# A change to a kernel

A Trainium2 kernel in raw Bass. Each change is traced through the code before it is run; then its result is given, and at the end why.

## The inputs

From the reference program:

~~~python
kernel_name = 'mk_sandwich_d1_jaxref_r8_9686e9'
~~~

The reference program's inputs, by name, type and shape:

~~~text
L0_attn_x: float32 [16, 512, 128]
L0_attn_norm_w: float32 [128]
L0_attn_norm_b: float32 [128]
L0_attn_in_proj_w: float32 [128, 512]
L0_attn_conv_w: float32 [256, 4]
L0_attn_conv_b: float32 [256]
L0_attn_x_proj_w: float32 [256, 160]
L0_attn_dt_proj_w: float32 [128, 256]
L0_attn_dt_proj_b: float32 [256]
L0_attn_A_log: float32 [256, 16]
L0_attn_D_param: float32 [256]
L0_attn_out_proj_w: float32 [256, 128]
L0_ffn_router_weight: float32 [16, 128]
L0_ffn_router_bias: float32 [16]
L0_ffn_gate_proj_bias: float32 [16, 256]
L0_ffn_up_proj_bias: float32 [16, 256]
L0_ffn_down_proj_bias: float32 [16, 128]
L0_ffn_gate_proj_blocks: uint8 [16, 256, 64]
L0_ffn_gate_proj_scales: uint8 [16, 256, 4]
L0_ffn_up_proj_blocks: uint8 [16, 256, 64]
L0_ffn_up_proj_scales: uint8 [16, 256, 4]
L0_ffn_down_proj_blocks: uint8 [16, 128, 128]
L0_ffn_down_proj_scales: uint8 [16, 128, 8]
~~~

## The kernel

This version passes the check below. Parts that the changes do not touch are left out, as marked.

~~~python
# ... lines 1 to 3 stand in the diff
F32, BF16, I32, U32, U8 = (mybir.dt.float32, mybir.dt.bfloat16, mybir.dt.int32,
                           mybir.dt.uint32, mybir.dt.uint8)
F8 = mybir.dt.float8e4
ALU = mybir.AluOpType
ACT = mybir.ActivationFunctionType
AX = mybir.AxisListType
P = 128
NB, L, DM = 16, 512, 128
DI, NS, TAPS = 256, 16, 4
HALF = DI // P
JT = L // P
TOKENS = NB * L
NE, FI, TOPK = 16, 256, 4
FH = FI // P
EPS = 1e-5
GATE_MAX, SIG_SCALE = 7.0, 1.702
TILE = 256
REGION = TOKENS + TILE
NT = TOKENS * TOPK // TILE + NE
ROW = 3 * DM + 4
ID, WEIGHT = 3 * DM // 2, 3 * DM // 2 + 1
NO_TOKEN = 1 << 20
CHUNKS, CW = 12, 1024
def build(nc, x, norm_w, norm_b, in_w, conv_w, conv_b, xp_w, dt_w, dt_b, a_log, d_par, out_w,
          rt_w, rt_b, g_bias, u_bias, d_bias, g_blk, g_scl, u_blk, u_scl, d_blk, d_scl, out):
    rows_d = nc.dram_tensor("expert_rows", ((NE + 1) * REGION, ROW // 2), U32).ap()
    yk_d = nc.dram_tensor("expert_out", (TOKENS * TOPK, DM), F32).ap()
    x1_d = nc.dram_tensor("x_mid", (NB, L, DM), F32).ap()
    with ExitStack() as ctx:
        def sb(name, shape, dt=F32):
            return ctx.enter_context(nc.sbuf_tensor(name, shape, dt))
        keep = dict(
            ident=sb("ident", [P, P]), identb=sb("identb", [P, P], BF16),
            w_all=sb("w_all", [P, CHUNKS * CW], BF16),
            bg=sb("bg", [P, NE * FH]), bu=sb("bu", [P, NE * FH]),
            wx=sb("wx", [P, 2 * DI]), wc=sb("wc", [P, TAPS, DI]),
            xpw=sb("xpw", [P, HALF, P + 2 * NS]), xpw3=sb("xpw3", [P, HALF, 3, 2 * NS]),
            dtw=sb("dtw", [P, DI]), ow=sb("ow", [P, HALF, DM]), a_neg=sb("a_neg", [P, HALF, NS]),
            nw=sb("nw", [P, 1]), nbias=sb("nbias", [P, 1]), cb=sb("cb", [P, HALF]),
            dtb=sb("dtb", [P, HALF]), dpar=sb("dpar", [P, HALF]), rtw=sb("rtw", [P, NE]),
            rtb=sb("rtb", [P, NE]), sel=sb("sel", [96, 2 * NS, P], BF16),
            tri=sb("tri", [P, P], BF16), onesb=sb("onesb", [P, P], BF16),
            eps_col=sb("eps_col", [P, 1]), one_col=sb("one_col", [P, 1]), dg=sb("dg", [P, HALF, P]),
            tab_e=sb("tab_e", [1, NT], I32), tab_r=sb("tab_r", [1, NT], I32),
            hs_wd=sb("hs_wd", [P, 4 * HALF * L]),
            cs_bd=sb("cs_bd", [P, 4 * L]),
            base=sb("base", [P, NE]), ebase=sb("ebase", [P, NE]), iota_e=sb("iota_e", [P, NE]),
        )
        setup_phase(nc, keep, g_blk, g_scl, u_blk, u_scl, d_blk, d_scl, g_bias, u_bias, norm_w,
                    norm_b, in_w, conv_w, conv_b, xp_w, dt_w, dt_b, a_log, d_par, out_w, rt_w,
# ... lines 54 to 57 left out
def setup_phase(nc, keep, g_blk, g_scl, u_blk, u_scl, d_blk, d_scl, g_bias, u_bias, norm_w,
                norm_b, in_w, conv_w, conv_b, xp_w, dt_w, dt_b, a_log, d_par, out_w, rt_w, rt_b):
    ident, identb, w_all = keep["ident"], keep["identb"], keep["w_all"]
    with ExitStack() as ctx:
        def sb(name, shape, dt=F32):
            return ctx.enter_context(nc.sbuf_tensor(name, shape, dt))
        def sem(name):
            return ctx.enter_context(nc.semaphore(name))
# ... lines 66 to 75 left out
        loaded, loaded_g, loaded_u, loaded_d, made, link, quant, turned, stored = (
            sem(n) for n in ("loaded", "loaded_g", "loaded_u", "loaded_d", "made", "link",
                             "quant", "turned", "stored"))
        w_in, a_exp, sel_made = sem("w_in"), sem("a_exp"), sem("sel_made")
# ... lines 80 to 83 left out
        def _(sp):
            for m, (blk, scl, done) in enumerate(((g_blk, g_scl, loaded_g),
                                                  (u_blk, u_scl, loaded_u))):
                for h in range(FH):
                    dst = codes_w[:, m * CB:(m + 1) * CB].rearrange(
                        "p (e h c) -> p e h c", e=NE, h=FH)[:, :, h, :]
                    sp.dma_start(dst, blk[:, h * P:(h + 1) * P, :].rearrange("e p c -> p e c")
                                 ).then_inc(done, 16)
                    dst = scl_w[:, m * 32:(m + 1) * 32].rearrange(
                        "p (e h c) -> p e h c", e=NE, h=FH)[:, :, h, :]
                    sp.dma_start(dst, scl[:, h * P:(h + 1) * P, :].rearrange("e p c -> p e c"),
                                 allow_slow_non_contiguous=True).then_inc(done, 16)
# ... lines 96 to 99 left out
            for dst, src in ((keep["bg"], g_bias), (keep["bu"], u_bias)):
                for h in range(FH):
                    sp.dma_start(dst[:].rearrange("p (e h) -> p e h", h=FH)[:, :, h:h + 1],
# ... lines 103 to 122 left out
        def _(pool):
# ... lines 124 to 133 left out
            nc.gpsimd.tensor_scalar(keep["ebase"][:], keep["iota_e"][:], float(REGION), None,
                                    ALU.mult).then_inc(made, 1)
# ... lines 136 to 143 left out
            for part in range(3):
                pool.wait_ge(sel_made, 2 + part)
                nc.gpsimd.affine_select(out=sel[:], in_=sel[:], compare_op=ALU.not_equal,
                                        fill=1.0, base=-32 * part, pattern=[[-1, 2 * NS], [0, P]],
                                        channel_multiplier=1).then_inc(sel_made, 1)
            nc.gpsimd.affine_select(out=tri[:], in_=tri[:], compare_op=ALU.is_ge, fill=1.0,
                                    base=0, pattern=[[-1, P]], channel_multiplier=1)
        @block.vector
        def _(dve):
            words = [loaded_g, loaded_u, loaded_d]
            W = 4 * CB // 4
            steps = 0
            def step(ins):
                ins.then_inc(link, 1)
            for m in range(3):
                dve.wait_ge(words[m], 16 * LOADS[m])
                w = codes_w[:, m * W:(m + 1) * W]
                lo, hi = (t[:].bitcast(U32)[:, m * W:(m + 1) * W] for t in (lo8, hi8))
                if m:
                    dve.wait_ge(link, steps)
                tmp = [part[:, i, 0:W] for i in range(4)]
                step(nc.vector.tensor_scalar(tmp[0], w, 0x07070707, 2, ALU.bitwise_and,
                                             ALU.logical_shift_left))
                step(nc.vector.tensor_scalar(tmp[1], w, 0x08080808, 4, ALU.bitwise_and,
                                             ALU.logical_shift_left))
                step(nc.vector.tensor_scalar(tmp[2], w, 2, 0x1c1c1c1c, ALU.logical_shift_right,
                                             ALU.bitwise_and))
                step(nc.vector.tensor_scalar(tmp[3], w, 0x80808080, None, ALU.bitwise_and))
                sc = scl32[:, m * 128:(m + 1) * 128]
                step(nc.vector.tensor_copy(sc, scl8[:, m * 128:(m + 1) * 128]))
                dve.wait_ge(link, steps + 4)
                step(nc.vector.tensor_tensor(lo, tmp[0], tmp[1], ALU.bitwise_or))
                step(nc.vector.tensor_tensor(hi, tmp[2], tmp[3], ALU.bitwise_or))
                dve.wait_ge(link, steps + 5)
                step(nc.vector.tensor_scalar(sc, sc, 23, None, ALU.logical_shift_left))
                steps += 8
                dve.wait_ge(link, steps)
                for c in range(4 * m, 4 * m + 4):
                    u = c % 2
                    if c >= 2:
                        dve.wait_ge(turned, c - 1)
                    pair = wq[:, u, :].rearrange("p (b k t) -> p b k t", k=16, t=2)
                    scale = scl32[:, c * 32:(c + 1) * 32].bitcast(F32).rearrange(
                        "p (b o) -> p b o", o=1).to_broadcast([P, 32, 16])
                    for t, src in enumerate((lo8, hi8)):
                        last = nc.vector.tensor_tensor(
                            pair[:, :, :, t],
                            src[:, c * CB:(c + 1) * CB].bitcast(F8).rearrange(
                                "p (b k) -> p b k", k=16), scale, ALU.mult)
# ... lines 193 to 198 stand in the diff
                                        ALU.mult)
            for h in range(HALF):
                nc.vector.tensor_copy(
                    keep["xpw3"][:, h],
                    keep["xpw"][:, h:h + 1, P:].to_broadcast([P, 3, 2 * NS]))
            dve.wait_ge(made, 3)
            for h in range(HALF):
                nc.vector.tensor_scalar(keep["dg"][:, h], ident[:], keep["dpar"][:, h:h + 1],
                                        None, ALU.mult)
            dve.wait_ge(a_exp, 1)
            nc.vector.tensor_scalar(keep["a_neg"][:], keep["a_neg"][:], -1.0, None, ALU.mult)
        @block.tensor
        def _(pe):
            pe.wait_ge(made, 3)
            for c in range(CHUNKS):
                u = c % 2
                pe.wait_ge(quant, c + 1)
                if c >= 2:
                    pe.wait_ge(stored, c - 1)
                for t in range(CW // P):
                    last = nc.tensor.transpose(wps[u][:, t * P:(t + 1) * P],
                                               wq[:, u, t * P:(t + 1) * P], identb[:])
                last.then_inc(turned, 1)
        @block.scalar
        def _(act):
            for c in range(CHUNKS):
                act.wait_ge(turned, c + 1)
                nc.scalar.activation(w_all[:, c * CW:(c + 1) * CW], wps[c % 2][:], ACT.Copy,
                                     scale=64.0).then_inc(stored, 1)
            act.wait_ge(w_in, NW * 16)
            nc.scalar.activation(keep["a_neg"][:], keep["a_neg"][:], ACT.Exp).then_inc(a_exp, 1)
def mamba_phase(nc, keep, x, d_bias, rows_d, x1_d):
    ident, identb = keep["ident"], keep["identb"]
    base, iota_e = keep["base"], keep["iota_e"]
    RING = 4
    AHEAD = 2
    LAG = 3
    with ExitStack() as ctx:
        def sb(name, shape, dt=F32):
            return ctx.enter_context(nc.sbuf_tensor(name, shape, dt))
        def bank(name):
            return ctx.enter_context(nc.psum_tensor(name, [P, 512], F32))
        def sem(name):
            return ctx.enter_context(nc.semaphore(name))
        wx, wc, xpw, xpw3, dtw, ow, a_neg, nw, nbias, cb, dtb, dg, rtw, rtb = (
            keep[n] for n in ("wx", "wc", "xpw", "xpw3", "dtw", "ow", "a_neg", "nw", "nbias",
                              "cb", "dtb", "dg", "rtw", "rtb"))
        sel, tri, onesb, eps_col, one_col = (keep[n] for n in ("sel", "tri", "onesb", "eps_col",
                                                               "one_col"))
# ... lines 248 to 257 left out
        xa = sb("xa", [P, JT, DM])
# ... lines 259 to 263 left out
        hn = sb("hn", [P, JT, DM])
# ... lines 265 to 272 left out
        dA = sb("dA", [P, RING, HALF * L])
        dBu = sb("dBu", [P, 2, HALF * L])
        cs = keep["cs_bd"][:].rearrange("p (r l) -> p r l", r=RING)
        hs = keep["hs_wd"][:].rearrange("p (r l) -> p r l", r=RING)
        hc = sb("hc", [P, RING, HALF * L])
        xb = sb("xb", [P, JT, DM])
        y2 = sb("y2", [P, HALF * L])
        o = sb("o", [P, JT, DM])
# ... lines 281 to 285 left out
        x1s = sb("x1s", [P, JT, DM])
        xn = sb("xn", [P, JT, DM])
        xnT = sb("xnT", [P, L])
        rest = sb("rest", [P, JT, DM])
# ... lines 290 to 305 left out
        spans = dict(cmp=NT * NE, ti=NT, ef=NT, valid=NT, rowf=NT, cnt=NE, cnti=NE, ntile=NE,
# ... lines 307 to 316 left out
        bdf, bdr = hc_free[0:96, 0:NE * DM], hc_free[0:96, NE * DM:2 * NE * DM]
        bdm = az[:].bitcast(BF16)[0:96, :]
        bds = keep["cs_bd"][:].bitcast(BF16)[0:96, 0:NE * DM]
# ... lines 320 to 331 left out
        S = {n: sem(n) for n in names}
# ... lines 333 to 343 left out
        def early(b, k):
            return isinstance(b, int) and b < k
# ... lines 346 to 352 left out
        def _(sp):
            def load_x(b, dst, done):
                sp.dma_start(dst[:], x[bass.ds(b, 1)].rearrange("a (j p) c -> p (a j) c", p=P)
                             ).then_inc(S[done], 16)
            def store_x1(b):
                sp.wait_ge(S["x1_ready"], b + 1)
                sp.dma_start(x1_d[bass.ds(b, 1)].rearrange("a (j p) c -> p (a j) c", p=P), x1s[:]
# ... lines 360 to 374 left out
            sp.dma_start(bdf, d_bias.rearrange("(o e) h -> o (e h)", o=1).to_broadcast(
                [96, NE * DM])).then_inc(S["bd_in"], 16)
            sp.wait_ge(S["pad_made"], 2)
            sp.wait_ge(S["end_ready"], 1)
            with sp.Fori(0, NE) as e:
                end = sp.value_load(endi[0:1, bass.ds(e, 1)], min_val=0,
                                    max_val=NE * REGION - TILE)
                sp.dma_start(rows_d[bass.ds(end, TILE), :].rearrange("(p s) c -> p s c", s=2),
                             pad.bitcast(U32)).then_inc(S["padded"], 16)
            sp.dma_start(rows_d[NE * REGION:NE * REGION + TILE, :].rearrange(
# ... lines 385 to 388 left out
        def _(act):
            def exp_ln_tables():
                nc.scalar.preload_act_table_set("natural_log_exp_and_others")
            def pre_r1(b, p):
                act.wait_ge(S["var_ready"], b + 1)
                nc.scalar.activation(lnv[:], mv[:, p, :, 1], ACT.Ln, bias=eps_col[:]
                                     ).then_inc(S["rs_act"], 1)
                act.wait_ge(S["rs_act"], 2 * b + 1)
                nc.scalar.activation(r1[:, p], lnv[:], ACT.Exp, scale=-0.5
                                     ).then_inc(S["r1_ready"], 1)
            def pre_r2(b, p):
                act.wait_ge(S["q_ready"], b + 1)
                nc.scalar.activation(lnv[:], qv[:], ACT.Ln, bias=eps_col[:]
                                     ).then_inc(S["rs_act"], 1)
                act.wait_ge(S["rs_act"], 2 * b + 2)
                nc.scalar.activation(r2[:], lnv[:], ACT.Exp, scale=-0.5
                                     ).then_inc(S["r2_ready"], 1)
            def normal(dst, src, r, mr, done):
                for j in range(JT):
                    last = nc.scalar.activation(dst[:, j, :], src[:, j, :], ACT.Identity,
                                                scale=r[:, j:j + 1], bias=mr[:, j:j + 1])
                last.then_inc(done, 1)
# ... lines 411 to 420 left out
            def pre_hT(b, p):
                act.wait_ge(S["hT_ps"], b + 1)
                nc.scalar.activation(hT[:, TAPS - 1:], pP[:], ACT.Identity, scale=nw[:],
                                     bias=nbias[:]).then_inc(S["hT_ready"], 1)
            def pre_xs(b, p, h):
# ... lines 426 to 428 left out
                nc.scalar.activation(lin[:, 0, h], pP[:], ACT.Identity,
                                     bias=cb[:, h:h + 1]).then_inc(S["xs_ready"], 1)
            def pre_res(b, p, h):
                act.wait_ge(S["res_ps"], 2 * b + h + 1)
                nc.scalar.activation(lin[:, 1, h], pP[:], ACT.Copy
                                     ).then_inc(S["sres_ready"], 1)
            def pre_silu(b, p):
# ... lines 436 to 439 left out
                nc.scalar.activation(xsr[:, p], lin[:], ACT.Silu).then_inc(S["silu_ready"], 1)
                exp_ln_tables()
            def pre_dr(b, p):
                act.wait_ge(S["dr_ps"], b + 1)
                nc.scalar.activation(dr[:], pP[:], ACT.Copy).then_inc(S["dr_ready"], 1)
            def pre_z(b, p, h):
# ... lines 446 to 448 left out
                nc.scalar.activation(zt[:, h * L:(h + 1) * L], pP[:], ACT.Identity,
                                     bias=dtb[:, h:h + 1]).then_inc(S["z_ready"], 1)
            def pre_bc(b, p):
# ... lines 452 to 454 left out
                nc.scalar.activation(bcf[:], pP[0:96, :], ACT.Copy)
                nc.scalar.activation(bcs[:, p], pP[0:96, :], ACT.Copy
# ... lines 457 to 460 left out
            def pre_softplus_exp(b, p):
                act.wait_ge(S["pre_act"], 2 * b + 1)
                nc.scalar.activation(az[:], az[:], ACT.Exp, scale=-1.0
                                     ).then_inc(S["pre_act"], 1)
            def pre_softplus_ln(b, p):
                act.wait_ge(S["pre_act"], 2 * b + 2)
                nc.scalar.activation(az[:], az[:], ACT.Ln, bias=one_col[:]
                                     ).then_inc(S["ln_ready"], 1)
            def decay(b, p, n):
# ... lines 470 to 472 left out
                if not early(g, RING):
                    act.wait_ge(S["h_done"], g - RING + 1)
                buf = dA[:, n % RING]
                nc.scalar.activation(buf[:, 0:L], delta[:, p, 0:L], ACT.Exp,
                                     scale=a_neg[:, 0, n:n + 1])
                nc.scalar.activation(buf[:, L + 1:], delta[:, p, L + 1:], ACT.Exp,
                                     scale=a_neg[:, 1, n:n + 1]).then_inc(S["da_ready"], 1)
            def copy_c(b, p, n):
                g = b * NS + n
                act.wait_ge(S["c_ps"], g + 1)
                if not early(g, RING):
                    act.wait_ge(S["hc_ready"], g - RING + 1)
                nc.scalar.activation(cs[:, n % RING], pC[n % 2][:], ACT.Copy
                                     ).then_inc(S["cs_ready"], 1)
            def post_rstd(b, ready, v, l, r, done, k):
                act.wait_ge(ready, b + 1)
                nc.scalar.activation(l[:], v[:, :, 1], ACT.Ln, bias=eps_col[:]
                                     ).then_inc(S["post_act"], 1)
                act.wait_ge(S["post_act"], POST_ACT * b + k)
                nc.scalar.activation(r[:], l[:], ACT.Exp, scale=-0.5).then_inc(done, 1)
            def post_xnT(b, p):
                act.wait_ge(S["xnT_ps"], b + 1)
                nc.scalar.activation(xnT[:], pQ[:], ACT.Copy).then_inc(S["xnT_ready"], 1)
            def post_hi(b, p):
# ... lines 497 to 499 left out
                nc.scalar.activation(rows[:, p, :, 0:DM], xn[:], ACT.Copy
                                     ).then_inc(S["rhi_ready"], 1)
            def post_rank(b):
# ... lines 503 to 505 left out
                nc.scalar.activation(rk[:], pQ[:, 0:(JT + 1) * NE], ACT.Copy
                                     ).then_inc(S["rk_done"], 1)
            def post_mid(b, p):
                act.wait_ge(S["rr_ready"], b + 1)
                nc.scalar.activation(rows[:, p, :, DM:2 * DM], rest[:], ACT.Copy
# ... lines 511 to 588 left out
            nc.scalar.activation(keep["hs_wd"][:], keep["w_all"][:, 8 * CW:], ACT.Copy)
            act.wait_ge(S["bd_in"], 16)
            nc.scalar.activation(bds, bdf, ACT.Copy).then_inc(S["bdh_ready"], 1)
        @block.gpsimd
        def _(pool):
            def scaled_state(b, n):
# ... lines 595 to 597 left out
                if not early(g, RING):
                    pool.wait_ge(S["hc_used"], g - RING + 1)
                nc.gpsimd.tensor_tensor(
                    hc[:, n % RING].rearrange("p (h l) -> p h l", h=HALF),
                    hs[:, n % RING].rearrange("p (h l) -> p h l", h=HALF),
                    cs[:, n % RING].rearrange("p (o l) -> p o l", o=1).to_broadcast([P, HALF, L]),
                    ALU.mult).then_inc(S["hc_ready"], 1)
            def scatter(b, p, k, j):
                words = rows[:].bitcast(U32)[:, p]
                if j == 0:
                    if k == 0:
                        pool.wait_ge(S["rows_ready"], b + 1)
                        pool.wait_ge(S["slots_ready"], b + 1)
                        pool.sem_inc(S["passed"], 1)
                        nc.gpsimd.tensor_copy(words[:, :, ID], idb[:]).then_inc(S["meta"], 1)
                    else:
                        pool.wait_ge(S["sc_done"], b * 256 + 64 * k)
                        pool.sem_inc(S["passed"], 1)
                        nc.gpsimd.tensor_scalar(words[:, :, ID], words[:, :, ID], 1, None,
                                                ALU.add).then_inc(S["meta"], 1)
                    nc.gpsimd.tensor_copy(words[:, :, WEIGHT].bitcast(F32), wts[:, p, :, k]
                                          ).then_inc(S["meta"], 1)
                    pool.wait_ge(S["meta"], b * META + 2 * k + 2)
                    pool.sem_inc(S["passed"], 1)
                    if k == TOPK - 1:
                        nc.gpsimd.tensor_scalar(idb[:], idb[:], TOPK * L, None, ALU.add
                                                ).then_inc(S["meta"], 1)
                c = j * TOPK + k
                nc.gpsimd.indirect_dma_start(
                    rows_d, bass.IndirectOffsetOnAxis(ap=slu[:, p, c:c + 1], axis=0),
# ... lines 628 to 646 left out
            nc.gpsimd.iota(T["ti"], [[1, NT]], base=0, channel_multiplier=0,
# ... lines 648 to 654 left out
        def _(dve):
            def stats(src, sts, chain, at):
# ... lines 657 to 659 left out
                dve.sem_inc(S["passed"], 1)
            def aggregate(m, sts, done):
                for j in range(JT):
                    last = nc.vector.bn_aggr(m[:, j, :], sts[:, j, :])
                last.then_inc(done, 1)
            def normal(dst, src, m, r, last_sem):
                for j in range(JT):
                    last = nc.vector.tensor_scalar(dst[:, j, :], src[:, j, :], m[:, j, 0:1],
                                                   r[:, j:j + 1], ALU.subtract, ALU.mult)
# ... lines 669 to 675 left out
            def pre_q(b, p):
                dve.wait_ge(S["r1_ready"], b + 1)
                nc.vector.tensor_tensor(qv[:], mv[:, p, :, 1], r1[:, p], ALU.mult
                                        ).then_inc(S["pre"], 1)
                dve.wait_ge(S["pre"], b * PRE + 5)
                nc.vector.tensor_tensor(qv[:], qv[:], r1[:, p], ALU.mult
                                        ).then_inc(S["q_ready"], 1)
            def pre_norm(b, p):
# ... lines 684 to 686 left out
                nc.vector.tensor_tensor(r12[:], r1[:, p], r2[:], ALU.mult
                                        ).then_inc(S["pre"], 1)
                dve.wait_ge(S["pre"], b * PRE + 6)
                nc.vector.scalar_tensor_tensor(m12[:], mv[:, p, :, 0], -1.0, r12[:], ALU.mult,
                                               ALU.mult).then_inc(S["m12_ready"], 1)
# ... lines 692 to 701 left out
            def pre_delta(b, p):
                dve.wait_ge(S["ln_ready"], b + 1)
                nc.vector.scalar_tensor_tensor(delta[:, p], zt[:], 0.0, az[:], ALU.max, ALU.add
                                               ).then_inc(S["delta_ready"], 1)
                dve.wait_ge(S["delta_ready"], b + 1)
                nc.vector.tensor_tensor(du[:, p].rearrange("p h l -> p (h l)"), delta[:, p],
                                        xs[:, p].rearrange("p h l -> p (h l)"), ALU.mult
                                        ).then_inc(S["du_ready"], 1)
            def drive(b, p, n):
# ... lines 711 to 716 left out
                nc.vector.tensor_tensor(
                    dBu[:, n % 2].rearrange("p (h l) -> p h l", h=HALF), du[:, p],
                    pB[n % 2][:].rearrange("p (o l) -> p o l", o=1).to_broadcast([P, HALF, L]),
                    ALU.mult).then_inc(S["dbu_ready"], 1)
            def scan(b, n):
# ... lines 722 to 724 left out
                if not early(g, RING):
                    dve.wait_ge(S["hc_ready"], g - RING + 1)
                nc.vector.tensor_tensor_scan(hs[:, n % RING], dA[:, n % RING], dBu[:, n % 2],
                                             0.0, ALU.mult, ALU.add).then_inc(S["h_done"], 1)
# ... lines 729 to 733 left out
            def post_y(b, p):
# ... lines 735 to 737 left out
                nc.vector.tensor_tensor(y2[:], sres[:, p].rearrange("p h l -> p (h l)"), pY[:],
                                        ALU.mult).then_inc(S["y3_ready"], 1)
            def post_o(b):
                dve.wait_ge(S["skip_ready"], b + 1)
                dve.wait_ge(S["op_ps"], b + 1)
                nc.vector.tensor_tensor(o[:].rearrange("p j c -> p (j c)"),
                                        o[:].rearrange("p j c -> p (j c)"), pQ[:], ALU.add
# ... lines 745 to 748 left out
            def post_x1(b):
# ... lines 750 to 755 left out
                nc.vector.tensor_tensor(x1s[:], o[:], xb[:], ALU.add
# ... lines 757 to 760 left out
            def post_xn(b):
                dve.wait_ge(S["xr_ready"], b + 1)
                nc.vector.scalar_tensor_tensor(m3[:], mv3[:, :, 0], -1.0, rr3[:], ALU.mult,
                                               ALU.mult).then_inc(S["m3_ready"], 1)
            def post_rest(b, p):
                dve.wait_ge(S["rhi_ready"], b + 1)
                nc.vector.tensor_tensor(rest[:], xn[:], rows[:, p, :, 0:DM], ALU.subtract
                                        ).then_inc(S["rr_ready"], 1)
            def post_lo(b, p):
                dve.wait_ge(S["rmid_ready"], b + 1)
                nc.vector.tensor_tensor(rows[:, p, :, 2 * DM:3 * DM], rest[:],
                                        rows[:, p, :, DM:2 * DM], ALU.subtract
                                        ).then_inc(S["rows_ready"], 1)
            def post_top(b):
                dve.wait_ge(S["lg_ps"], b + 1)
                nc.vector.tensor_tensor(
                    lg[:], pQ[:, 0:JT * NE].rearrange("p (j e) -> p j e", e=NE),
                    rtb[:].rearrange("p (o e) -> p o e", o=1).to_broadcast([P, JT, NE]),
                    ALU.add).then_inc(S["lg_done"], 1)
                dve.wait_ge(S["lg_done"], b + 1)
                dve.sem_inc(S["passed"], 1)
# ... lines 782 to 785 left out
                dve.sem_inc(S["passed"], 1)
# ... lines 787 to 802 left out
                with nc.allow_low_precision(reason="sums of at most one 1: exact in bf16"):
                    for j in range(JT):
                        last = nc.vector.tensor_reduce(picked[:, j],
                                                       hot[:, j].rearrange("p k e -> p e k"),
                                                       AX.X, ALU.add)
                last.then_inc(S["m_ready"], 1)
            def post_slots(b, p):
                dve.wait_ge(S["ex_ready"], b + 1)
                nc.vector.tensor_reduce(sm[:], ex[:], AX.X, ALU.add).then_inc(S["post"], 1)
# ... lines 812 to 816 left out
                nc.vector.tensor_tensor(
                    wts[:, p], ex[:],
                    rc[:].rearrange("p (j o) -> p j o", o=1).to_broadcast([P, JT, TOPK]),
                    ALU.mult)
                dve.wait_ge(S["rk_done"], b + 1)
                nc.vector.tensor_tensor(
                    pos[:], rk[:, 0:JT * NE].rearrange("p (j e) -> p j e", e=NE),
                    base[:].rearrange("p (o e) -> p o e", o=1).to_broadcast([P, JT, NE]),
                    ALU.add).then_inc(S["post"], 1)
                dve.wait_ge(S["post"], b * POST + 16)
                nc.vector.tensor_tensor(base[:], base[:], rk[:, JT * NE:], ALU.add)
                for j in range(JT):
                    last = nc.vector.tensor_tensor(
                        hp[:, j], hot[:, j],
                        pos[:, j:j + 1].to_broadcast([P, TOPK, NE]), ALU.mult)
                last.then_inc(S["post"], 1)
                dve.wait_ge(S["post"], b * POST + 17)
                nc.vector.tensor_reduce(slf[:], hp[:].rearrange("p j k e -> p (j k) e"), AX.X,
                                        ALU.add).then_inc(S["post"], 1)
# ... lines 836 to 899 left out
            chain(nc.vector.tensor_scalar(cnti, T["cnt"], float(TILE - 1), None, ALU.add))
            chain(nc.vector.tensor_scalar(cnti, cnti, 8, None, ALU.logical_shift_right))
            chain(nc.vector.tensor_copy(T["ntile"], cnti))
            chain(nc.vector.tensor_tensor_scan(T["cum"], T["ones_e"], T["ntile"], 0.0, ALU.mult,
                                               ALU.add))
            chain(nc.vector.tensor_tensor(T["first"], T["cum"], T["ntile"], ALU.subtract))
            chain(nc.vector.scalar_tensor_tensor(T["first"], T["first"], -float(TILE),
                                                 keep["ebase"][0:1, :], ALU.mult, ALU.add))
            wide = [1, NT, NE]
# ... lines 909 to 912 left out
            chain(nc.vector.tensor_reduce(T["ef"], cmp, AX.X, ALU.add))
# ... lines 914 to 918 left out
            chain(nc.vector.tensor_tensor(
                cmp, cmp, T["first"].rearrange("p (o e) -> p o e", o=1).to_broadcast(wide),
                ALU.mult))
            chain(nc.vector.tensor_reduce(T["rowf"], cmp, AX.X, ALU.add))
            chain(nc.vector.tensor_scalar(T["ti"], T["ti"], float(TILE), -float(NE * REGION),
                                          ALU.mult, ALU.add))
            chain(nc.vector.tensor_tensor(T["ti"], T["ti"], T["valid"], ALU.mult))
            chain(nc.vector.scalar_tensor_tensor(T["rowf"], T["rowf"], float(NE * REGION), T["ti"],
                                                 ALU.add, ALU.add))
            chain(nc.vector.tensor_scalar(keep["tab_e"][:], T["ef"], float(NE - 1), None, ALU.min))
# ... lines 929 to 937 left out
        def _(pe):
# ... lines 939 to 998 left out
            def gather_state(b, n, h):
# ... lines 1000 to 1004 left out
                last = mm(pY[:, h * L:(h + 1) * L], ident[:], hc[:, n % RING, h * L:(h + 1) * L],
# ... lines 1006 to 1010 left out
            def post_out(b):
# ... lines 1012 to 1014 left out
                for j in range(JT):
                    for h in range(HALF):
                        last = mm(pQ[:, j * DM:(j + 1) * DM],
# ... lines 1018 to 1073 left out
                elif post and slot == 14:
                    post_rank(b - 1)
            def batch(b, p):
                pre, post = not late(b, 1), not early(b, 1)
                for n in range(NS):
                    second = following(b, p, n, 2)
                    if second:
                        spread_b(*second)
                    if n >= LAG:
                        first_of(b, p, n, pre, post)
                    before = (b, n - LAG) if n >= LAG else (b - 1, NS + n - LAG)
                    if n >= LAG or post:
                        gather_state(*before, 0)
                    if second:
                        spread_c(*second)
                    if n in (13, 14):
                        add_direct(p, n - 13)
                    if n >= LAG or post:
                        gather_state(*before, 1)
                    if n < LAG:
                        first_of(b, p, n, pre, post)
                    second_of(b, p, n, pre, post)
            pe.wait_ge(S["w_pool"], 3)
            for slot in range(NS):
                first_of(-1, 1, slot, True, False)
                second_of(-1, 1, slot, True, False)
            spread_b(0, 0, 0)
            spread_b(0, 0, 1)
            spread_c(0, 0, 0)
            spread_c(0, 0, 1)
            schedule(pe, batch)
            for n in range(NS - LAG, NS):
                for h in range(HALF):
                    gather_state(NB - 1, n, h)
            for slot in range(NS):
                first_of(NB, 0, slot, False, True)
                second_of(NB, 0, slot, False, True)
def expert_phase(nc, keep, rows_d, yk_d):
    identb, w_all, wd32 = keep["identb"], keep["w_all"], keep["hs_wd"]
    bds = keep["cs_bd"][:].bitcast(BF16)[0:96, 0:NE * DM]
    tab_e, tab_r = keep["tab_e"], keep["tab_r"]
    RING = 8
    LEAD, LAG = 2, 2
    with ExitStack() as ctx:
        def sb(name, shape, dt=F32):
            return ctx.enter_context(nc.sbuf_tensor(name, shape, dt))
        def bank(name, dt=F32):
            return ctx.enter_context(nc.psum_tensor(name, [P, 2048 // (4 if dt == F32 else 2)],
                                                    dt))
        def sem(name):
# ... lines 1124 to 1130 stand in the diff
        yo = sb("yo", [P, 4, 2, DM])
        pick = sb("pick", [96, P], BF16)
        pX = [bank(f"pX{i}", BF16) for i in range(2)]
        pG = [bank(f"pG{i}") for i in range(2)]
        pU = [bank(f"pU{i}") for i in range(2)]
# ... lines 1136 to 1144 stand in the diff
        def schedule(eng, tile):
            for t in range(RING):
                tile(t, t)
            with eng.Fori(1, NT // RING - 1) as i:
                for u in range(RING):
                    tile(i * RING + u, u)
            for t in range(NT - RING, NT):
                tile(t, t % RING)
        def early(t, k):
            return isinstance(t, int) and t < k
        def late(t, k):
            return isinstance(t, int) and t >= NT - k
        def scattered(t, u):
            if isinstance(t, int):
                return 32 * (t // 4 + 1)
            return (t - u) * 8 + (u // 4) * 32 + 32
        @block.sync
        def _(sp):
            def tile(t, u):
                row = sp.value_load(tab_r[0:1, bass.ds(t, 1)], min_val=0, max_val=NE * REGION)
                if not early(t, RING):
                    sp.wait_ge(y_out[u % 4], scattered(t - RING, u))
                sp.dma_start(xr[:].bitcast(U32)[:, u], rows_d[bass.ds(row, TILE), :].rearrange(
                    "(p s) c -> p s c", s=2)).then_inc(rows_in[u], 16)
            schedule(sp, tile)
        @block.gpsimd
        def _(pool):
            nc.gpsimd.memset(pick[:], 0.0).then_inc(pick_made, 1)
            for part in range(3):
                pool.wait_ge(pick_made, part + 1)
                nc.gpsimd.affine_select(out=pick[:], in_=pick[:], compare_op=ALU.not_equal,
# ... lines 1176 to 1185 stand in the diff
                        yo[:, u % 4, sx, :], None, bounds_check=TOKENS * TOPK - 1,
                        oob_is_err=False).then_inc(y_out[u % 4], 16)
            schedule(pool, tile)
            for q in range(4):
                pool.wait_ge(y_out[q], 8 * NT)
        @block.scalar
        def _(act):
            def evac_x(t, u):
                act.wait_ge(xT_ps, t + 1)
                if not early(t, 4):
                    act.wait_ge(u_ps, t - 3)
                nc.scalar.activation(xT[:, u % 4], pX[u % 2][:, 0:3 * TILE], ACT.Copy
                                     ).then_inc(xT_ready, 1)
            def evac_y(t, u):
                act.wait_ge(o_ps, t + 1)
# ... lines 1201 to 1220 stand in the diff
                evac_x(t, t)
            schedule(act, tile)
            for t in range(NT - LAG, NT):
# ... lines 1224 to 1244 stand in the diff
                        ut[:, q, h * TILE:(h + 1) * TILE], pU[q][:, h * TILE:(h + 1) * TILE],
                        keep["bu"][:, bass.ds(e * FH + h, 1)], GATE_MAX + 1.0, ALU.add, ALU.min)
# ... lines 1247 to 1268 stand in the diff
            def turn(t, u):
                turns = 16 * (t // RING + 1) if isinstance(t, int) else (t - u) * (
                    16 // RING) + 16
                pe.wait_ge(rows_in[u], turns)
                if not early(t, 2):
                    pe.wait_ge(xT_ready, t - 1)
                for part in range(3):
                    for sx in range(2):
                        at = (part * 2 + sx) * P
                        last = nc.tensor.transpose(pX[u % 2][:, at:at + P],
                                                   xr[:, u, sx, part * DM:(part + 1) * DM],
                                                   identb[:])
                last.then_inc(xT_ps, 1)
            def expert_of(t):
                return pe.value_load(tab_e[0:1, bass.ds(t, 1)], min_val=0, max_val=NE - 1)
            held = {}
# ... lines 1285 to 1291 stand in the diff
                    for h in range(FH):
                        for part in range(3):
                            last = mm(ps[q][:, h * TILE:(h + 1) * TILE],
                                      w_all[:, bass.ds(m * 4 * CW + (e * FH + h) * P, P)],
                                      xT[:, u % 4, part * TILE:(part + 1) * TILE],
                                      start=(part == 0), stop=(part == 2))
                    last.then_inc(done, 1)
# ... lines 1299 to 1305 stand in the diff
                    mm(dst, pick[:], bds[:, bass.ds(e * DM, DM)], start=True, stop=False)
                    for h in range(FH):
                        last = mm(dst, it[:, q, h * TILE + sx * P:h * TILE + (sx + 1) * P],
                                  wd32[:, bass.ds((e * FH + h) * DM, DM)], start=False,
                                  stop=(h == FH - 1))
                last.then_inc(o_ps, 1)
            def tile(t, u):
                held[u] = expert_of(t)
                if u < LAG and not early(t, LAG):
                    held[u - LAG] = expert_of(t - LAG)
                gate_up(t, u, held[u])
                if not early(t, LAG):
                    down(t - LAG, u % 2, held[u - LAG])
                if not late(t, LEAD):
                    turn(t + LEAD, (u + LEAD) % RING)
            for t in range(LEAD):
                turn(t, t)
            pe.wait_ge(pick_made, 4)
            schedule(pe, tile)
            for t in range(NT - LAG, NT):
                down(t, t % 2, expert_of(t))
def combine_phase(nc, keep, yk_d, x1_d, out):
    with ExitStack() as ctx:
        def sb(name, shape, dt=F32):
            return ctx.enter_context(nc.sbuf_tensor(name, shape, dt))
        def sem(name):
            return ctx.enter_context(nc.semaphore(name))
        SETS = 4
        yk = sb("yk", [P, SETS, JT, TOPK, DM])
        xm = sb("xm", [P, SETS, JT, DM])
        pair = sb("pair", [P, 2, JT, 2, DM])
        mo = sb("mo", [P, 2, JT, DM])
        res = sb("res", [P, 2, JT, DM])
        st = sb("stc", [P, 2, JT, 6])
        mv = sb("mvc", [P, 2, JT, 2])
        lnv, rr = sb("lnvc", [P, 2, JT]), sb("rrc", [P, 2, JT])
        eps = sb("epsc", [P, 1])
        yk_in = [sem(f"yk_in{q}") for q in range(SETS)]
        xm_in = [sem(f"xm_in{q}") for q in range(SETS)]
        stored = [sem(f"cstored{q}") for q in range(2)]
        eps_made, pair_ready, mo_ready, st_ready, v_ready, l_ready, r_ready, n_ready = (
            sem(n) for n in ("eps_made", "pair_ready", "mo_ready", "st_ready", "cv_ready",
                             "cl_ready", "cr_ready", "cn_ready"))
        res_ready, passed2 = sem("res_ready"), sem("passed2")
        block = ctx.enter_context(nc.Block())
        def schedule(eng, step):
            for c in range(SETS):
                step(c, c)
            with eng.Fori(1, NB // SETS) as i:
                for u in range(SETS):
                    step(i * SETS + u, u)
        def early(c, k):
            return isinstance(c, int) and c < k
# ... lines 1359 to 1362 left out
        def _(sp):
            def step(c, u):
                if not early(c, SETS):
                    sp.wait_ge(pair_ready, c - SETS + 1)
                sp.dma_start(yk[:, u].rearrange("p j k c -> p j (k c)"),
                             yk_d[bass.ds(c * L * TOPK, L * TOPK), :].rearrange(
# ... lines 1369 to 1371 left out
                sp.dma_start(xm[:, u], x1_d[bass.ds(c, 1)].rearrange(
# ... lines 1373 to 1375 left out
        def _(pool):
            nc.gpsimd.memset(eps[:], EPS).then_inc(eps_made, 1)
            def step(c, u):
# ... lines 1379 to 1381 left out
                pool.sem_inc(passed2, 1)
                nc.gpsimd.tensor_tensor(pair[:, u % 2], yk[:, u, :, 0:2], yk[:, u, :, 2:4],
                                        ALU.add).then_inc(pair_ready, 1)
            schedule(pool, step)
        @block.scalar
        def _(act):
            def step(c, u):
                q = u % 2
                act.wait_ge(v_ready, c + 1)
                nc.scalar.activation(lnv[:, q], mv[:, q, :, 1], ACT.Ln, bias=eps[:]
                                     ).then_inc(l_ready, 1)
                act.wait_ge(l_ready, c + 1)
                nc.scalar.activation(rr[:, q], lnv[:, q], ACT.Exp, scale=-0.5
                                     ).then_inc(r_ready, 1)
                act.wait_ge(res_ready, c + 1)
                act.dma_start(out[bass.ds(c, 1)].rearrange("a (j p) c -> p (a j) c", p=P),
# ... lines 1398 to 1404 left out
        def _(dve):
            def total(c, u):
# ... lines 1407 to 1410 left out
                nc.vector.tensor_tensor(mo[:, q], pair[:, q, :, 0], pair[:, q, :, 1], ALU.add
# ... lines 1412 to 1417 left out
                dve.sem_inc(passed2, 1)
# ... lines 1419 to 1421 left out
            def finish(c, u):
                q = u % 2
                dve.wait_ge(r_ready, c + 1)
                for j in range(JT):
                    last = nc.vector.tensor_scalar(mo[:, q, j], mo[:, q, j], mv[:, q, j, 0:1],
                                                   rr[:, q, j:j + 1], ALU.subtract, ALU.mult)
# ... lines 1428 to 1432 left out
                nc.vector.tensor_tensor(res[:, q], mo[:, q], xm[:, u], ALU.add
# ... lines 1434 to 1447 left out
_OUTS = [((NB, L, DM), 'float32')]
def kernel(**inputs):
    import numpy as _np
    import concourse.bacc as _bacc
    from concourse import mybir as _mybir
    from concourse.bass_utils import run_bass_kernel_spmd as _run
# ... lines 1454 to 1462 left out
    for i, (shape, dtype) in enumerate(_OUTS):
# ... lines 1464 to 1468 left out
~~~

## The check

Each version is built for the chip and then run in the instruction-level simulator with its race detector on. The run must end, and the outputs must be finite and agree with the reference within bounds. A version can fail by a data race, a semaphore race, a deadlock, NaN or inf, wrong values, a read of memory that it has not written, or a refusal by the build. The simulator fills memory that was never written with NaN and refuses most reads of bytes that still belong to an earlier tile.

## Change 1, to the kernel above

~~~diff
--- before.py
+++ after.py
@@ -1,3 +1,4 @@
+import math
 from contextlib import ExitStack
 import concourse.bass as bass
 from concourse import mybir
@@ -193,6 +194,7 @@
                     last.then_inc(quant, 1)
             dve.wait_ge(loaded, 16 * 4)
             nc.vector.tensor_scalar(keep["bu"][:], keep["bu"][:], 1.0, None, ALU.add)
+            nc.vector.tensor_scalar(keep["bg"][:], keep["bg"][:], SIG_SCALE, None, ALU.mult)
             dve.wait_ge(w_in, NW * 16)
             for k in range(TAPS):
                 nc.vector.tensor_tensor(keep["wc"][:, k], keep["wx"][:, 0:DI], cw[:, :, k],
@@ -1124,7 +1126,6 @@
             return ctx.enter_context(nc.semaphore(name))
         xr = sb("xr", [P, RING, 2, ROW], BF16)
         xT = sb("xT", [P, 4, 3 * TILE], BF16)
-        gt = sb("gt", [P, 2, FH * TILE])
         sg = sb("sg", [P, 2, FH * TILE])
         ut = sb("ut", [P, 2, FH * TILE])
         it = sb("it", [P, 2, FH * TILE])
@@ -1136,9 +1137,9 @@
         pO = [bank(f"pO{i}") for i in range(2)]
         pick_made, xT_ps, xT_ready, g_ps, u_ps = (
             sem(n) for n in ("pick_made", "xT_ps", "xT_ready", "g_ps", "u_ps"))
-        g_ready, u_ready, sg_ready, glu_ready, it_ready, o_ps, y_ready, e_passed = (
-            sem(n) for n in ("g_ready", "u_ready", "sg_ready", "glu_ready", "it_ready", "o_ps",
-                             "y_ready", "e_passed"))
+        u_ready, sg_ready, glu_ready, it_ready, o_ps, y0_ready, y1_ready, e_passed = (
+            sem(n) for n in ("u_ready", "sg_ready", "glu_ready", "it_ready", "o_ps", "y0_ready",
+                             "y1_ready", "e_passed"))
         rows_in = [sem(f"rows_in{r}") for r in range(RING)]
         y_out = [sem(f"y_out{q}") for q in range(4)]
         block = ctx.enter_context(nc.Block())
@@ -1176,10 +1177,10 @@
                                         fill=1.0, base=-32 * part, pattern=[[0, P]],
                                         channel_multiplier=1).then_inc(pick_made, 1)
             def tile(t, u):
-                pool.wait_ge(y_ready, t + 1)
-                pool.sem_inc(e_passed, 1)
                 ids = xr[:].bitcast(U32)
-                for sx in range(2):
+                for sx, y_ready in ((0, y0_ready), (1, y1_ready)):
+                    pool.wait_ge(y_ready, t + 1)
+                    pool.sem_inc(e_passed, 1)
                     nc.gpsimd.indirect_dma_start(
                         yk_d, bass.IndirectOffsetOnAxis(ap=ids[:, u, sx, ID:ID + 1],
                                                         axis=0),
@@ -1201,20 +1202,22 @@
                 if not early(t, 4):
                     act.wait_ge(y_out[u % 4], scattered(t - 4, (u - 4) % RING))
                 weight = xr[:].bitcast(F32)[:, u, :, WEIGHT]
-                for sx in range(2):
-                    last = nc.scalar.activation(yo[:, u % 4, sx],
-                                                pO[u % 2][:, sx * DM:(sx + 1) * DM],
-                                                ACT.Copy, scale=weight[:, sx:sx + 1])
-                last.then_inc(y_ready, 1)
+                nc.scalar.activation(yo[:, u % 4, 0], pO[u % 2][:, 0:DM], ACT.Copy,
+                                     scale=weight[:, 0:1]).then_inc(y0_ready, 1)
+            def glu(t, q):
+                e = act.value_load(tab_e[0:1, bass.ds(t, 1)], min_val=0, max_val=NE - 1)
+                act.wait_ge(g_ps, t + 1)
+                if not early(t, 2):
+                    act.wait_ge(it_ready, t - 1)
+                for h in range(FH):
+                    last = nc.scalar.activation(
+                        sg[:, q, h * TILE:(h + 1) * TILE], pG[q][:, h * TILE:(h + 1) * TILE],
+                        ACT.Silu, scale=SIG_SCALE, bias=keep["bg"][:, bass.ds(e * FH + h, 1)])
+                last.then_inc(sg_ready, 1)
             def tile(t, u):
-                q = u % 2
+                glu(t, u % 2)
                 if not early(t, LAG):
                     evac_y(t - LAG, (u - LAG) % RING)
-                act.wait_ge(g_ready, t + 1)
-                if not early(t, 2):
-                    act.wait_ge(glu_ready, t - 1)
-                nc.scalar.activation(sg[:, q], gt[:, q], ACT.Sigmoid, scale=SIG_SCALE
-                                     ).then_inc(sg_ready, 1)
                 if not late(t, LEAD):
                     evac_x(t + LEAD, (u + LEAD) % RING)
             for t in range(LEAD):
@@ -1224,21 +1227,12 @@
                 evac_y(t, t % RING)
         @block.vector
         def _(dve):
-            def gate(t, q):
+            glu_max = GATE_MAX * SIG_SCALE / (1.0 + math.exp(-GATE_MAX * SIG_SCALE))
+            def up(t, q):
                 e = dve.value_load(tab_e[0:1, bass.ds(t, 1)], min_val=0, max_val=NE - 1)
-                dve.wait_ge(g_ps, t + 1)
+                dve.wait_ge(u_ps, t + 1)
                 if not early(t, 2):
-                    dve.wait_ge(sg_ready, t - 1)
                     dve.wait_ge(it_ready, t - 1)
-                dve.sem_inc(e_passed, 1)
-                for h in range(FH):
-                    last = nc.vector.tensor_scalar(
-                        gt[:, q, h * TILE:(h + 1) * TILE], pG[q][:, h * TILE:(h + 1) * TILE],
-                        keep["bg"][:, bass.ds(e * FH + h, 1)], GATE_MAX, ALU.add, ALU.min)
-                last.then_inc(g_ready, 1)
-                return e
-            def up(t, q, e):
-                dve.wait_ge(u_ps, t + 1)
                 dve.sem_inc(e_passed, 1)
                 for h in range(FH):
                     last = nc.vector.tensor_scalar(
@@ -1247,22 +1241,30 @@
                 last.then_inc(u_ready, 1)
             def inner(t, q):
                 dve.wait_ge(sg_ready, t + 1)
-                nc.vector.tensor_tensor(gt[:, q], gt[:, q], sg[:, q], ALU.mult
-                                        ).then_inc(glu_ready, 1)
+                nc.vector.tensor_scalar(sg[:, q], sg[:, q], glu_max, 1.0 / SIG_SCALE, ALU.min,
+                                        ALU.mult).then_inc(glu_ready, 1)
                 dve.wait_ge(glu_ready, t + 1)
                 dve.wait_ge(u_ready, t + 1)
                 if not early(t, 2):
                     dve.wait_ge(o_ps, t - 1)
-                nc.vector.scalar_tensor_tensor(it[:, q], ut[:, q], 1.0 - GATE_MAX, gt[:, q],
+                nc.vector.scalar_tensor_tensor(it[:, q], ut[:, q], 1.0 - GATE_MAX, sg[:, q],
                                                ALU.max, ALU.mult).then_inc(it_ready, 1)
+            def evac_y(t, u):
+                dve.wait_ge(o_ps, t + 1)
+                if not early(t, 4):
+                    dve.wait_ge(y_out[u % 4], scattered(t - 4, (u - 4) % RING))
+                dve.sem_inc(e_passed, 1)
+                weight = xr[:].bitcast(F32)[:, u, :, WEIGHT]
+                nc.vector.tensor_scalar(yo[:, u % 4, 1], pO[u % 2][:, DM:2 * DM], weight[:, 1:2],
+                                        None, ALU.mult).then_inc(y1_ready, 1)
             def tile(t, u):
-                q = u % 2
-                e = gate(t, q)
-                if not early(t, 1):
-                    inner(t - 1, 1 - q)
-                up(t, q, e)
+                up(t, u % 2)
+                inner(t, u % 2)
+                if not early(t, LAG):
+                    evac_y(t - LAG, (u - LAG) % RING)
             schedule(dve, tile)
-            inner(NT - 1, 1)
+            for t in range(NT - LAG, NT):
+                evac_y(t, t % RING)
         @block.tensor
         def _(pe):
             mm = nc.tensor.matmul
@@ -1285,7 +1287,7 @@
             def gate_up(t, u, e):
                 q = u % 2
                 pe.wait_ge(xT_ready, t + 1)
-                for m, (ps, done, left) in enumerate(((pG, g_ps, g_ready), (pU, u_ps, u_ready))):
+                for m, (ps, done, left) in enumerate(((pG, g_ps, sg_ready), (pU, u_ps, u_ready))):
                     if not early(t, 2):
                         pe.wait_ge(left, t - 1)
                     pe.sem_inc(e_passed, 1)
@@ -1299,7 +1301,8 @@
             def down(t, q, e):
                 pe.wait_ge(it_ready, t + 1)
                 if not early(t, 2):
-                    pe.wait_ge(y_ready, t - 1)
+                    pe.wait_ge(y0_ready, t - 1)
+                    pe.wait_ge(y1_ready, t - 1)
                 pe.sem_inc(e_passed, 1)
                 for sx in range(2):
                     dst = pO[q][:, sx * DM:(sx + 1) * DM]
~~~

### Trace

1. Diff, hunk by hunk.
- Import `math`.
- Setup: DVE multiplies `keep["bg"]` by `SIG_SCALE` in place, after `loaded`.
- Expert buffers: `gt` ([P,2,512] F32) is removed.
- Semaphores: `g_ready` and `y_ready` go; `y0_ready` and `y1_ready` arrive.
- Pool: each scatter waits for its own half's semaphore.
- ACT: `evac_y` handles half 0 only. A new `glu` reads `pG`, `tab_e`, `bg` and writes `sg`. `Sigmoid` from `gt` is gone.
- DVE: `gate` is removed, `up` loads `e`, `inner` clips and rescales `sg`, and a new `evac_y` handles half 1 of `pO`. Inner is no longer one tile late.
- PE: `pG` reuse waits for `sg_ready`; `pO` reuse waits for both y semaphores.

2. Is `bg` present when scaled? The issue loop covers `bg` and `bu`, with `FH` = 2 halves each, four DMAs. `dve.wait_ge(loaded, 16 * 4)` precedes both scalings. The increment line itself is left out, but 64 equals four full completions, which already include both tensors. The next DVE instruction scales a different tensor, so there is no same-engine hazard. The first readers of `bg` are in the later phase.

3. Is the arithmetic equal? The old form is min(g+b,7) times sigmoid(1.702·min(g+b,7)). The new activation computes Silu(1.702·g + 1.702·b). With z = 1.702(g+b), this is z·sigmoid(z). `glu_max` is Silu(11.914). Silu is below zero for negative z and increases for positive z, so clipping the output at `glu_max` equals clipping z at 11.914. Multiplying by `1.0 / SIG_SCALE` recovers the old value. `ut` keeps its +1 bias, min 8 and `max` with −6. Large negative z gives a value near zero, as before.

4. Operand legality. `glu` reads fp32 PSUM on ACT with a `[P,1]` SBUF bias, writing fp32 SBUF. DVE `evac_y` has one PSUM tensor input and a `[P,1]` fp32 pointer scalar, writing SBUF. `inner` uses immediates, then two SBUF tensors that both start at partition 0. `math.exp(-GATE_MAX * SIG_SCALE)` is a Python constant. `act.value_load(tab_e...)` has the same bounds as the DVE load, and `tab_e` was completed in the preceding phase. Memory use falls.

5. Slots of `sg`. Tile 0 writes slot 0, tile 1 slot 1, tile 2 slot 0. `glu(2)` waits `it_ready` >= 1, which inner(0) gives after both of its DVE instructions, the last reader of slot 0. In a middle trip, t=16 waits for 15, inner(14). Last, t=143 waits for 142, inner(141). DVE reads `sg` only after `sg_ready` t+1; ACT's queue is FIFO, so the increment on the h=1 activation follows h=0. The in-place DVE write is followed by `dve.wait_ge(glu_ready, t + 1)`.

6. Slots of `ut` and `it`. `up(2)` waits `it_ready` >= 1, so inner(0) has read `ut[:,0]`. `inner(2)` waits `o_ps` >= 1, so down(0) has read `it[:,0]`. `inner` also waits for `u_ready` before reading `ut`.

7. Reuse of `pG` and `pU`. PE tile 2 waits `sg_ready` >= 1 before `pG[0]`, and `glu(0)` is now its only reader. It waits `u_ready` >= 1 before `pU[0]`. Since `gate` is gone, no DVE read of `pG` remains outside this chain.

8. Can the new order deadlock? Tiles 0 and 1: PE runs gate_up(0) after evac_x(0) from ACT's prologue, then turn(2); ACT runs glu(0) and evac_x(2); DVE runs up(0) and inner(0). In tile 2, DVE inner(2) needs `o_ps` >= 1. PE down(0) needs only `it_ready` >= 1, already given, and comes after gate_up(2), which needs `xT_ready` >= 3, given by evac_x(2), and `sg_ready` and `u_ready` counts of 1. ACT glu(2) needs `it_ready` 1. At t=16: inner(16) needs `o_ps` 15, down(14); down(14) needs `it_ready` 15 and both y counts 13, given by the evacuations of tile 12 inside tile 14. All arrows point backwards. At the end, PE runs down(142), down(143), and ACT and DVE each evacuate 142 and 143. Every y semaphore reaches 144, and Pool's closing `8 * NT` = 1152 equals 36 tiles of 32.

9. Slots of `yo` and the meaning of `y_out`. Each tile adds 32. For tile 4, both ACT and DVE wait for `y_out[0]` >= 32, tile 0's two scatters. Tile 4's first scatter may be issued before DVE reaches its wait: can its 16 increments stand in for tile 0's? No: that scatter follows `y0_ready` 5, and ACT produced it only after `y_out[0]` >= 32. The count had reached 32 through tile 0 alone. In the loop at i=1, u=0, evac_y has t=6, u=6 and asks `scattered(2, 2)` = 0+0+32 = 32, correct for slot 2. At i=2 it asks 96, tile 10's count (tiles 2, 6, 10).

10. Lifetime of `xr`. DVE now reads `weight[:, 1:2]`. The load of tile 8 into slot 0 waits for tile 0's 32; the second scatter follows `y1_ready` 1, so DVE's read has completed, and the first covers ACT's. Arrival of the row reaches DVE through `rows_in`, PE's turn, and finally `o_ps`. Scatter sx=0 reads only the half that `y0_ready` covers.

11. Reuse of `pO`. down(2) waits `y0_ready` >= 1 and `y1_ready` >= 1 before writing `pO[0]`, so both reads of tile 0 are over. No write overlaps a read, and the byte ranges are 0..511 for ACT and 512..1023 for DVE.

12. Same bank, two readers: `pO` is a single 2 KiB bank. ACT and DVE both become ready at `o_ps` >= t+1, and nothing orders the two reads. The Trainium skill, PSUM page, says that reads of one bank × quadrant by ScalarE and VectorE at once collide, even at disjoint columns. On silicon this is a real hazard. Whether the simulator counts it is not settled by the printed lines: the reads touch different bytes and neither writes, so an ordinary overlap-with-write race does not exist. A rule on bank conflicts including read against read would catch it.

13. Increments of `e_passed` come from several engines with no printed wait on that semaphore, so they give no ambiguous wait. `y0_ready` has only ACT as incrementer and `y1_ready` only DVE; the waits of PE and Pool use each engine's monotone count.

14. Weighing: arithmetic, slot reuse, counts and progress all close. The riskiest access is DVE's `pO[u % 2][:, DM:2 * DM]` beside ACT's read of the other half. Against overwriting it is closed by `pe.wait_ge(y1_ready, t - 1)`; as a bank conflict it stays open. The forecast is a pass in the simulator, with a bank conflict as the main alternative.

Verdict before the run: it passes the check (chance of passing: 66 in 100).

### Result

The version failed with a data race.

~~~text
PsumBankConflict: PSUM bank conflict (core 0): DVE READ(pO0) and the earlier Activation READ(pO0) both use PSUM bank 6, partitions 0-31, and nothing orders them: the earlier instruction is Activation instruction #1354 and engine DVE is only synchronized with Activation instructions through #1353.
Prior Instruction I-6268 : ACT Activation wait:S[o_ps]>=1 out=[dt.float32@yo_set:[[1024, 128], [1, 128]]] in=[dt.float32@pO0_set:[[512, 128], [1, 128]], 0, dt.float32@xr_set+193:[[3104, 128], [194, 1]], 0] func=ActivationFunctionType.Copy  update:S[y0_ready]++1
Current Instruction I-7091 : DVE TensorScalarPtr out=[dt.float32@yo_set+128:[[1024, 128], [1, 128]]] in=[dt.float32@pO0_set+128:[[512, 128], [1, 128]], dt.float32@xr_set+387:[[3104, 128], [194, 1]]] op0=AluOpType.mult reverse0=False op1=AluOpType.bypass reverse1=False apply_transpose=False is_tensor_scalar_addr=False is_scalar_tensor_tensor=False is_tensor_tensor_scan=False negate_second_output=False  update:S[y1_ready]++1
~~~

## Trying a fix

Step 12 found it: DVE I-7091 (`pO0`, elements from 128) and Activation #1354 (I-6268) share bank 6, unordered, DVE being synchronized only through #1353. The DVE read needs Activation's completion; waiting on `y0_ready` supplies it and keeps both halves on their engines.

~~~diff
--- before.py
+++ after.py
@@ -1252,4 +1252,5 @@
             def evac_y(t, u):
                 dve.wait_ge(o_ps, t + 1)
+                dve.wait_ge(y0_ready, t + 1)
                 if not early(t, 4):
                     dve.wait_ge(y_out[u % 4], scattered(t - 4, (u - 4) % RING))
~~~

`y0_ready` at t + 1 means that Activation's read of tile t is complete, and PE already waits for both halves before rewriting the bank. The new wait could deadlock only if Activation's `evac_y(t)` needed DVE's; it needs `glu(t + 2)`, `o_ps` and older scatters. `inner(t + 2)` precedes the new wait, so progress holds. No count or space changes. A later fault hidden by this first stop remains possible, but a pass is likely. Chance of passing: 88 in 100.

The patched version passed the check.

The run confirms that ordering DVE's read after Activation's ends the conflict; the patched version was not run on a chip. The patch cures the fault and gives up the overlap of the two reads. The older `o_ps` wait in DVE's `evac_y` is now implied by `y0_ready`. "needs Activation's completion" is too strong: making Activation's `evac_y` wait for `y1_ready` >= t + 1 would order the reads too.

## Why change 1 failed

The rule that decides the case is on the Trainium skill's PSUM page: two engines may not be in one bank × quadrant at once, reads against reads and disjoint columns included. Before the change, ACT alone read both halves, in its queue's order, and `y_ready` held back PE's next write.

A chip would be harmed if the reads overlap: the page reports `PSUM_COLLISION`, status 1004, and mostly wrong data for colliding readers. No chip run of this kernel is shown.

The trace in hindsight. Step 12 found the exact pair, and the skill's rule against it. It then left open whether the simulator counts read against read, reasoning that without a write no ordinary race exists. Step 14 turned that into a forecast of a pass, which the run refuted; the hazard itself was already settled in step 12.

The check as printed does not name bank conflicts; the message shows that the race detector counts them, two reads included.

Step 11 is true as far as it goes: its ordering against PE's next write is correct. The byte ranges 0..511 and 512..1023 that it gives do not separate the two readers, because the rule goes by bank × quadrant. The recount of the semaphore values in steps 5 to 9 holds, and the patched version leaves those counts as they were.

To carry over. When a change puts two of PE, ACT and DVE on the same 32-partition quadrant of one PSUM bank, reads included, look for a semaphore that orders the two accesses against each other; a shared wait on the producer and disjoint columns do not do it.
